# Leftover-key attention path: probabilities restacked through a DRAM scratch, with stacked values and ones replacing the block-diagonal operands

A Trainium2 kernel in raw Bass, reviewed for correctness before it was run.

## The reference

~~~python
import numpy as np
import jax
import jax.numpy as jnp
def _softmax(x, axis=-1):
    return jax.nn.softmax(x, axis=axis)
def _gelu(x):
    return jax.nn.gelu(x, approximate=True)
def _silu(x):
    return jax.nn.silu(x)
def _sigmoid(x):
    return jax.nn.sigmoid(x)
def _layernorm(x, axis=-1, eps=1e-05):
    m = jnp.mean(x, axis=axis, keepdims=True)
    v = jnp.var(x, axis=axis, keepdims=True)
    return (x - m) / jnp.sqrt(v + eps)
def _scatter_add(tgt, idx, src, axis=0):
    return tgt.at[idx].add(src)
def _segment_sum(src, seg, n):
    return jax.ops.segment_sum(src, seg, n)
kernel_name = 'mk_flamingo_gated_d1_seqx_r2_7b05c7'
def setup_inputs(seed: int=0):
    np.random.seed(seed)
    _w = jnp.asarray
    def _rec_inputs():
        import jax
        import jax.numpy as jnp
        _rk = jax.random.key(seed)
        x = 7.22e-05 + 1 * jax.random.normal(jax.random.fold_in(_rk, 1), (4, 2048, 512), jnp.float32)
        _lenS = 2048 - jax.random.randint(jax.random.fold_in(_rk, 7), (4,), 0, max(1, 2048 // 4) + 1, jnp.int32)
        _lenS2 = 154 - jax.random.randint(jax.random.fold_in(_rk, 8), (4,), 0, max(1, 154 // 4) + 1, jnp.int32)
        _ctx_1024P = jax.random.normal(jax.random.fold_in(_rk, 11), (4, 16, 512), jnp.float32)
        _ctx_1024c = jax.random.dirichlet(jax.random.fold_in(_rk, 511), 0.3 * jnp.ones((16,), jnp.float32), (4, 154))
        _ctx_1024t = jnp.einsum('bsk,bkd->bsd', _ctx_1024c, _ctx_1024P)
        _ctx_1024t = _ctx_1024t * jax.lax.rsqrt(jnp.mean(jnp.square(_ctx_1024t)) + 1e-12) * 0.953939
        ctx_1024 = 4.14335e-05 + 0.999786 * (_ctx_1024t + 0.3 * jax.random.normal(jax.random.fold_in(_rk, 611), (4, 154, 512), jnp.float32))
        _g = jax.random.normal(jax.random.fold_in(_rk, 9001), (2, 1), jnp.float32)
        _g = jnp.sign(_g) * jnp.maximum(jnp.abs(_g), 1.0) + (_g == 0) * 1.0
        g_xattn = _g[0]
        g_ffn = _g[1]
        return (x, ctx_1024, g_xattn, g_ffn)
    x, ctx_1024, g_xattn, g_ffn = _rec_inputs()
    def _L0_xattn_setup():
        import jax, jax.numpy as jnp
        import numpy as np
        N_EMBD = 512
        N_HEAD = 16
        key = jax.random.key(seed)
        ks = jax.random.split(key, 8)
        C = N_EMBD
        s = 1.0 / np.sqrt(C)
        return {'x': jax.random.normal(ks[0], (8, 512, C), jnp.float32), 'encoder_output': jax.random.normal(ks[1], (8, 288, C), jnp.float32), 'Wq': jax.random.normal(ks[2], (C, C), jnp.float32) * s, 'bq': jnp.zeros((C,), jnp.float32), 'Wkv': jax.random.normal(ks[3], (2 * C, C), jnp.float32) * s, 'bkv': jnp.zeros((2 * C,), jnp.float32), 'Wo': jax.random.normal(ks[4], (C, C), jnp.float32) * s, 'bo': jnp.zeros((C,), jnp.float32)}
    _L0_xattn_all = _L0_xattn_setup()
    _L0_xattn_in = {k: v for k, v in _L0_xattn_all.items() if k in ('Wq', 'bq', 'Wkv', 'bkv', 'Wo', 'bo')}
    del _L0_xattn_all
    def _L0_ffn_setup():
        import jax, jax.numpy as jnp
        import numpy as np
        EXP_W, MAN_W = (4, 3)
        EXP_MAC, MAN_MAC = (5, 10)
        B, S, D = (8, 1024, 512)
        H = 4 * D
        def float_quantize(x, exp, man):
            bias = 2 ** (exp - 1) - 1
            min_exp = 1 - bias
            max_val = (2.0 - 2.0 ** (-man)) * 2.0 ** bias
            ax = jnp.abs(x)
            e = jnp.floor(jnp.log2(jnp.where(ax > 0, ax, 1.0)))
            e = jnp.maximum(e, float(min_exp))
            scale = jnp.exp2(e - man)
            q = jnp.round(x / scale) * scale
            q = jnp.where(jnp.abs(q) > max_val, jnp.sign(x) * jnp.inf, q)
            return jnp.where(ax == 0, x, q)
        key = jax.random.key(seed)
        k = jax.random.split(key, 5)
        return {'x': jax.random.normal(k[0], (B, S, D), dtype=jnp.float32), 'w1': jax.random.normal(k[1], (H, D), dtype=jnp.float32) * 0.02, 'b1': jax.random.normal(k[2], (H,), dtype=jnp.float32) * 0.02, 'w2': jax.random.normal(k[3], (D, H), dtype=jnp.float32) * 0.02, 'b2': jax.random.normal(k[4], (D,), dtype=jnp.float32) * 0.02}
    _L0_ffn_all = _L0_ffn_setup()
    _L0_ffn_in = {k: v for k, v in _L0_ffn_all.items() if k in ('w1', 'b1', 'w2', 'b2')}
    del _L0_ffn_all
    return {'x': x, 'ctx_1024': ctx_1024, 'g_xattn': g_xattn, 'g_ffn': g_ffn, 'L0_xattn_Wq': _L0_xattn_in['Wq'], 'L0_xattn_bq': _L0_xattn_in['bq'], 'L0_xattn_Wkv': _L0_xattn_in['Wkv'], 'L0_xattn_bkv': _L0_xattn_in['bkv'], 'L0_xattn_Wo': _L0_xattn_in['Wo'], 'L0_xattn_bo': _L0_xattn_in['bo'], 'L0_ffn_w1': _L0_ffn_in['w1'], 'L0_ffn_b1': _L0_ffn_in['b1'], 'L0_ffn_w2': _L0_ffn_in['w2'], 'L0_ffn_b2': _L0_ffn_in['b2']}
def reference(x, ctx_1024, g_xattn, g_ffn, L0_xattn_Wq, L0_xattn_bq, L0_xattn_Wkv, L0_xattn_bkv, L0_xattn_Wo, L0_xattn_bo, L0_ffn_w1, L0_ffn_b1, L0_ffn_w2, L0_ffn_b2):
    import jax
    import jax.numpy as jnp
    def _L0_xattn_ref(x, encoder_output, Wq, bq, Wkv, bkv, Wo, bo):
        import jax, jax.numpy as jnp
        import numpy as np
        N_EMBD = 512
        N_HEAD = 16
        B, T, C = x.shape
        I = encoder_output.shape[1]
        H, D = (N_HEAD, C // N_HEAD)
        q = jnp.einsum('btc,oc->bto', x, Wq) + bq
        kv = jnp.einsum('bic,oc->bio', encoder_output, Wkv) + bkv
        k, v = (kv[..., :C], kv[..., C:])
        q = q.reshape(B, T, H, D).transpose(0, 2, 1, 3)
        k = k.reshape(B, I, H, D).transpose(0, 2, 1, 3)
        v = v.reshape(B, I, H, D).transpose(0, 2, 1, 3)
        att = jnp.einsum('bhtd,bhid->bhti', q, k) * (1.0 / np.sqrt(D))
        att = jax.nn.softmax(att, axis=-1)
        y = jnp.einsum('bhti,bhid->bhtd', att, v)
        y = y.transpose(0, 2, 1, 3).reshape(B, T, C)
        return jnp.einsum('btc,oc->bto', y, Wo) + bo
    def _L0_ffn_ref(x, w1, b1, w2, b2):
        import jax, jax.numpy as jnp
        import numpy as np
        EXP_W, MAN_W = (4, 3)
        EXP_MAC, MAN_MAC = (5, 10)
        B, S, D = (8, 1024, 512)
        H = 4 * D
        def float_quantize(x, exp, man):
            bias = 2 ** (exp - 1) - 1
            min_exp = 1 - bias
            max_val = (2.0 - 2.0 ** (-man)) * 2.0 ** bias
            ax = jnp.abs(x)
            e = jnp.floor(jnp.log2(jnp.where(ax > 0, ax, 1.0)))
            e = jnp.maximum(e, float(min_exp))
            scale = jnp.exp2(e - man)
            q = jnp.round(x / scale) * scale
            q = jnp.where(jnp.abs(q) > max_val, jnp.sign(x) * jnp.inf, q)
            return jnp.where(ax == 0, x, q)
        h = jax.nn.relu(jnp.einsum('bsd,hd->bsh', x, w1) + b1)
        hq = float_quantize(h, EXP_W, MAN_W)
        wq = float_quantize(w2, EXP_W, MAN_W)
        bq = float_quantize(b2, EXP_MAC, MAN_MAC)
        out = jnp.einsum('bsh,dh->bsd', hq, wq) + bq
        out = float_quantize(out, EXP_MAC, MAN_MAC)
        return out
    x = x + jnp.tanh(g_xattn[0]) * _L0_xattn_ref(_layernorm(x, axis=-1), ctx_1024, L0_xattn_Wq, L0_xattn_bq, L0_xattn_Wkv, L0_xattn_bkv, L0_xattn_Wo, L0_xattn_bo)
    x = x + jnp.tanh(g_ffn[0]) * _L0_ffn_ref(_layernorm(x, axis=-1), L0_ffn_w1, L0_ffn_b1, L0_ffn_w2, L0_ffn_b2)
    return x
_drawn_inputs = setup_inputs
def setup_inputs(seed=0):
    import zlib
    import numpy as np
    out = dict(_drawn_inputs(seed))
    spreads = {'L0_xattn_bq': (0.0, 0.498), 'L0_xattn_bkv': (0.0, 0.1), 'L0_xattn_bo': (0.0, 0.1)}
    factors = {'L0_ffn_b1': 4.458, 'L0_ffn_b2': 3.458}
    for name, (base, spread) in spreads.items():
        noise = np.random.default_rng([zlib.crc32(name.encode()), seed]).standard_normal(out[name].shape)
        drawn = base * np.exp(spread * noise) if base else spread * noise
        out[name] = jnp.asarray(drawn.astype(out[name].dtype))
    for name, factor in factors.items():
        out[name] = (out[name] * factor).astype(out[name].dtype)
    return out
~~~

## The kernel before

This version passed the check below.

Parts that the change does not touch are left out, as marked.

~~~python
from contextlib import ExitStack
import concourse.bass as bass
from concourse import mybir
F32 = mybir.dt.float32
F16 = mybir.dt.float16
F8 = mybir.dt.float8e4
U32 = mybir.dt.uint32
ALU = mybir.AluOpType
ACT = mybir.ActivationFunctionType
AX = mybir.AxisListType
ABSMAX = bass.bass_isa.ReduceOp.absmax
P = 128
C = 512
KT = C // P
NH, DH = 16, 32
GH = P // DH
HID = 2048
HT = HID // P
TILES = 4
CHUNK = TILES * P
DMA = 16
STACK = 3
HALF_COLS = CHUNK // 2
PASSES = ((0, 0), (0, 1), (1, 0))
XS = 256.0
LN_EPS = 1e-5
TINY = 1e-30
PROB_LOG = 4.1588830833596715
SHIFT = 2.0 ** 14
Q_LOG, K_LOG = 10, 12
W_LOG = 13
PERIOD = 28
XLOAD_AT = [-40, -38, -36, -34]
LN1_STAT_AT = [-33, -30, -27, -24]
LN1_APPLY_AT = [-32, -29, -26, -23]
XSPLIT_AT = [-31, -28, -25, -22]
XTURN_AT = [-30, -27, -24, -21]
Q_AT = [-12, -10, -8, -6]
STACK_AT = [-8, -2]
MAX_AT = [-10, -9, -8, -7, -6, -5, -4, -3, 2, 3, 4, 5, 6, 7, 8, 9]
SHIFT_AT = [-3, 9]
FIRST_MAX_AT = [-10, -9, -8, -7, -6, -5, -4, -3, -2, -1, 0, 1, 2, 3, 4, 5]
FIRST_SHIFT_AT = [-3, 5]
KBLK_AT = [-18]
KST_AT = [-16, -2]
VBLK_AT = [-24]
LEFT_AT = [0, 7, 14, 21]
MAIN_AT = [7 * m + 1 + h for m in range(KT) for h in range(GH)]
VALUE_AT = [7, 14, 21, 28]
NORMAL_AT = [7, 8, 14, 15, 21, 22, 28, 29]
SPLIT_Y_AT = [9, 16, 23, 30]
RELOAD_AT = [28, 29, 30, 31]
RESID_AT = [30, 31, 32, 33]
O_AT = [33, 34, 35, 36]
LN2_AT = [34, 35, 36, 37]
X2TURN_AT = [35, 36, 37, 38]
HIDDEN_AT = [41, 42, 43, 45, 47, 49, 51, 52, 53, 54, 55, 56, 57, 58, 59, 60]
FFN_AT = [65, 66, 67, 68]
STORE_AT = [66, 67, 68, 69]
FIRST, LAST = -10, 70
KV_STEPS = {4: [-10, -9, -8, -7], 5: [-6, -5, -4, -3], 6: [-2, -2, -1, -1], 7: [0, 0, 1, 1],
            8: [2, 2, 3, 3], 9: [4, 4, 5, 5], 10: [6, 7, 8, 9], 11: [10, 11, 12, 13], 12: [14, 15, 16, 17]}
WQ_HI, WQ_LO = {0: 0}, {0: 6}
W1_LATE = {2: 7}
W1_SUM = {2: 9}
W_FOLD = {0: 10}
WO_HI, WO_LO = {0: 11}, {0: 12}
# ... lines 68 to 71 left out
def build(nc, x, ctx_t, g_xattn, g_ffn, wq_t, bq, wk_t, bk, wv_t, bv, wo_t, bo, w1_t, b1, w2_t, b2, out):
    NB, NK = ctx_t.shape[2], ctx_t.shape[3]
    NCH = x.shape[0] // CHUNK
    CPB = NCH // NB
    LEFT = NK - P
    KW = P + DH
    HALF = NB // 2 * NK
    HK = 2 * NK
    x_dram = x.rearrange("(n p) d -> n p d", p=P)
    out_dram = out.rearrange("(n p) d -> n p d", p=P)
    with ExitStack() as es:
        def sb(name, shape, dt):
            return es.enter_context(nc.sbuf_tensor(name, shape, dt))
        def sem(name):
            return es.enter_context(nc.semaphore(name))
        w1 = sb("w1", [P, 4, 2, KT, C], F16)
        w2 = sb("w2", [P, HT, C], F8)
        wq = sb("wq", [P, 2, KT, C], F16)
        wo = sb("wo", [P, 2, KT, C], F16)
        kst = sb("kst", [P, 2, KT, NB * NK], F16)
        kcat = sb("kcat", [P, NH, KW], F16)
        kblk = sb("kblk", [P, KT, GH * NK], F16)
        vmain = sb("vmain", [P, NB, 2, C], F16)
        vleft = sb("vleft", [P, 2, C], F16)
        vblk = sb("vblk", [P, 2, 2, KT, P], F16)
        ones = sb("ones", [P, DH], F16)
        ones_left = sb("ones_left", [P, P], F16)
        qstack = sb("qstack", [P, NH, CHUNK], F16)
        qparts = sb("qparts", [P, 2, KT, CHUNK], F16)
        resid = sb("resid", [P, 2, TILES, C], F32)
        xin = sb("xin", [P, TILES, C], F32)
        x16 = sb("x16", [P, 2, 2, C], F16)
        xT = sb("xT", [P, 2, KT, CHUNK], F16)
        late_a = sb("late_a", [P, 2048], F32)
        late_b = sb("late_b", [P, 2048], F32)
        pmain = sb("pmain", [P, GH, 2, CHUNK], F16)
        pleft = sb("pleft", [P, 2, 2, CHUNK], F16)
        p32 = sb("p32", [P, 2, CHUNK], F32)
        y32 = sb("y32", [P, CHUNK], F32)
        yT = sb("yT", [P, 2, KT, CHUNK], F16)
        xn2 = sb("xn2", [P, C], F32)
        x2_16 = sb("x2_16", [P, 2, 2, C], F16)
        ffn16 = sb("ffn16", [P, C], F16)
        q32 = sb("q32", [P, CHUNK], F32)
        gbo = sb("gbo", [P, C], F32)
        bq2 = sb("bq2", [P, C], F16)
        smax = sb("smax", [P, 2 * GH, TILES], F32)
        neg16 = sb("neg16", [P, 32], F16)
        negT = sb("negT", [P, 2, 32], F16)
        bns = sb("bns", [P, 2, 6], F32)
        mv1 = sb("mv1", [P, TILES, 2], F32)
# ... lines 123 to 129 left out
        gates = sb("gates", [P, 2], F32)
        bias_s = sb("bias_s", [P, 8], F32)
        mag = sb("mag", [P, 32], F32)
        fold_a = sb("fold_a", [P, 32], F32)
        fold_b = sb("fold_b", [P, 8], F32)
        sums = sb("sums", [P, 32], F32)
        amax = sb("amax", [P, 32], F32)
        pw = sb("pw", [P, 8], F32)
        rp = sb("rp", [P, 8], F32)
        ident = sb("ident", [P, P], F32)
        sc = sb("sc", [P, 16], F32)
        wsc = sb("wsc", [P, 4, 2], F32)
        x2T = late_a[:].bitcast(F16).rearrange("p (a k t) -> p a k t", a=2, k=KT)
        hT = late_b[:].bitcast(F8).rearrange("p (j t) -> p j t", j=HT)
        resid_stage = [resid[:, n].rearrange("p t n -> p (t n)") for n in range(2)]
        w2_raw = w2[:].rearrange("p j n -> p (j n)").bitcast(F32)
        wq_raw, wo_raw = late_a[:], resid_stage[1]
        w1_stage = [late_b[:], resid_stage[0], late_a[:], w2_raw]
        w2_stage = resid_stage[1]
        w1_flat = w1[:].rearrange("p q a k n -> p (q a k n)").bitcast(F32)
        WKV, CTX = KT * C, KT * NB * NK
        wk_raw, wv_raw = w1_flat[:, 0:WKV], w1_flat[:, WKV:2 * WKV]
        ctx_raw = w1_flat[:, 2 * WKV:2 * WKV + CTX]
        ctx_left = w1_flat[:, 2 * WKV + CTX:2 * WKV + CTX + KT * NB * LEFT]
        xT_raw = xT[:].rearrange("p a k t -> p (a k t)").bitcast(F32).rearrange("p (k t) -> p k t", k=KT)
        kv_stage = x2_16[:].rearrange("p t a n -> p (t a n)").bitcast(F32)
        bv32 = xn2[:]
        def bank(name):
            return es.enter_context(nc.psum_tensor(name, [P, 512], F32))
        m_ps = es.enter_context(nc.psum_tensor("m_ps", [P, 2, 512], F32))
        s_ps = [bank("s_ps0"), bank("s_ps1")]
        d_ps = bank("d_ps")
        y_ps = bank("y_ps")
        ring = [bank("ring0"), bank("ring1")]
        score_view = m_ps[:, :, 0:HK].rearrange("p a (h k) -> p a h k", h=2)
        x_in = [sem(f"x_in{t}") for t in range(TILES)]
        resid_in = [sem(f"resid_in{t}") for t in range(TILES)]
        stored = [sem(f"stored{t}") for t in range(TILES)]
        stack_in = [sem("stack_in0"), sem("stack_in1")]
        shift_in = [sem("shift_in0"), sem("shift_in1")]
        xt_in = [sem("xt_in0"), sem("xt_in1")]
        x2t_in = [sem("x2t_in0"), sem("x2t_in1")]
        kblk_in, vblk_in = sem("kblk_in"), sem("vblk_in")
        kcat_in = [sem("kcat_in0"), sem("kcat_in1")]
        ln1_bn, ln1_stats, ln1_var, ln1_rs, ln1_done = (sem("ln1_" + n) for n in ("bn", "stats", "var", "rs", "done"))
        ln2_bn, ln2_stats, ln2_var, ln2_rs, ln2_done = (sem("ln2_" + n) for n in ("bn", "stats", "var", "rs", "done"))
        x_hi_done, x_split = sem("x_hi_done"), sem("x_split")
        x2_hi_done, x2_split = sem("x2_hi_done"), sem("x2_split")
        q_done, q_moved, q_hi, q_lo = sem("q_done"), sem("q_moved"), sem("q_hi"), sem("q_lo")
        scored, maxed, negated, shifted = sem("scored"), sem("maxed"), sem("negated"), sem("shifted")
        lifted, exped, prob_lo = sem("lifted"), sem("exped"), sem("prob_lo")
        den_done, inverted = sem("den_done"), sem("inverted")
        valued, y_scaled, y_hi_done, y_lo_done = sem("valued"), sem("y_scaled"), sem("y_hi_done"), sem("y_lo_done")
        o_done, o_moved, resid_ready = sem("o_done"), sem("o_moved"), sem("resid_ready")
        hid_done, hid_moved = sem("hid_done"), sem("hid_moved")
# ... lines 185 to 197 left out
        KV_JOBS = ([("k", m, 0) for m in range(KT)] + [("left", 0, 0), ("v", 0, 0)]
                   + [("k", m, 1) for m in range(KT)] + [("v", b, 0) for b in range(1, NB)])
        EARLY = KT + 2
# ... lines 201 to 215 left out
        def kv_steps(stage_fn, b):
            for n, beats in KV_STEPS.items():
                for k, beat in enumerate(beats):
                    if beat == b:
                        stage_fn(n, k)
        def run_batch(stage_fn, at, b):
            for k, r in enumerate(at):
                c, rest = divmod(b - r, PERIOD)
                if rest == 0 and 0 < c < NCH and c % CPB == 0:
                    stage_fn(c // CPB, k)
        turn_bank = [s_ps[0][:], s_ps[1][:], m_ps[:, 0, :], m_ps[:, 1, :]]
        first_bank = {("kv", 0, 0): y_ps, ("kv", 0, 1): d_ps, ("q", 0, 0): s_ps[0], ("q", 0, 1): s_ps[1]}
        ring_jobs = [("kv", 0, 2), ("kv", 0, 3), ("q", 0, 2), ("q", 0, 3)]
        for beat in range(FIRST, (NCH - 1) * PERIOD + LAST):
# ... lines 230 to 233 left out
        def ring_bank(kind, c, k):
            if (kind, c, k) in first_bank:
                return first_bank[kind, c, k]
            return ring[ring_place[kind, c, k] % 2]
        def group(c, m):
            return c * KT + m
        def unit(c, m, u):
            return group(c, m) * (GH + 1) + u
        def q_stage(c, m):
# ... lines 243 to 247 left out
        def kv_parts(n):
# ... lines 249 to 251 left out
            if kind == "v":
                return [vmain[:, m, a, :] for a in range(2)], P, C
            return [vleft[0:NB * LEFT, a, :] for a in range(2)], NB * LEFT, C
        def key_blocks(b, pair):
            for g in range(GH):
                for r in range(STACK):
                    yield (kcat[DH * r:DH * r + DH, 8 * pair + g:8 * pair + 8:GH, 0:NK],
                           kst[DH * g:DH * g + DH, r % 2, 2 * pair:2 * pair + 2, b * NK:(b + 1) * NK])
        block = es.enter_context(nc.Block())
        @block.sync
        def _(sp):
# ... lines 263 to 268 left out
            def turn_x(c, t):
                if t == 0:
                    sp.wait_ge(q_done, c * KT)
                for part, split in enumerate((x_hi_done, x_split)):
                    sp.wait_ge(split, (c - 1) * TILES + t + 1)
                    sp.dma_start_transpose(xT[:, part, :, t * P:t * P + P], x16[:, t % 2, part, :]
                                           ).then_inc(xt_in[t % 2], DMA)
            def turn_x2(c, t):
                if t == 0 and c:
                    sp.wait_ge(hid_done, c * HT)
                if t == 0 and c == 0:
                    sp.wait_ge(w1_ready, W1_ORDER.index(2) + 1)
                for part, split in enumerate((x2_hi_done, x2_split)):
                    sp.wait_ge(split, c * TILES + t + 1)
                    sp.dma_start_transpose(x2T[:, part, :, t * P:t * P + P], x2_16[:, t % 2, part, :]
                                           ).then_inc(x2t_in[t % 2], DMA)
            def lifted_before(c, pair):
                if c:
                    sp.wait_ge(lifted, unit(c - 1, 2 * pair + 2, 0))
            def q_stack(c, pair):
                sp.wait_ge(q_lo, c * KT + 2 * pair + 2)
                lifted_before(c, pair)
                for g in range(GH):
                    for r in range(STACK):
                        sp.dma_start(qstack[DH * r:DH * r + DH, 8 * pair + g:8 * pair + 8:GH, :],
                                     qparts[DH * g:DH * g + DH, r // 2, 2 * pair:2 * pair + 2, :]
                                     ).then_inc(stack_in[pair], DMA)
            def shift_row(c, pair):
# ... lines 297 to 301 left out
            def keys_diagonal(b, k):
# ... lines 303 to 305 left out
                    sp.wait_ge(kv_hi, KT)
                    sp.wait_ge(cleared, 2)
                if b == 2:
                    sp.wait_ge(kv_lo, EARLY + KT)
                for h in range(GH):
                    sp.dma_start(kblk[DH * h:DH * h + DH, :, h * NK:(h + 1) * NK],
                                 kst[DH * h:DH * h + DH, 0, :, b * NK:(b + 1) * NK]).then_inc(kblk_in, DMA)
            def keys_stacked(b, pair):
                if b:
                    lifted_before(b * CPB, pair)
                for dst, src in key_blocks(b, pair):
                    sp.dma_start(dst, src).then_inc(kcat_in[pair], DMA)
            def values_diagonal(b, k):
                if b > 1:
                    sp.wait_ge(valued, (b - 1) * CPB * KT)
                if b == 0:
                    sp.wait_ge(kv_lo, KT + 1)
                for h in range(GH):
                    for a in range(2):
                        sp.dma_start(vblk[DH * h:DH * h + LEFT, b % 2, a, :, DH * h:DH * h + DH],
                                     vleft[LEFT * b:LEFT * b + LEFT, a, :].rearrange("p (m h d) -> p m h d", m=KT, h=GH)[:, :, h, :]
                                     ).then_inc(vblk_in, DMA)
            def reload(c, t):
                if c >= 2:
                    sp.wait_ge(stored[t], (c - 1) * DMA)
                elif t == 0 and c:
                    sp.wait_ge(w2_ready, 4)
                elif t == 0:
                    sp.wait_ge(w1_ready, W1_ORDER.index(1) + 1)
                sp.dma_start(resid[:, c % 2, t, :], x_dram[c * TILES + t]).then_inc(resid_in[t], DMA)
            def store(c, t):
                sp.wait_ge(out_ready, c * TILES + t + 1)
                sp.dma_start(out_dram[c * TILES + t], resid[:, c % 2, t, :]).then_inc(stored[t], DMA)
            def w2_load(n):
# ... lines 340 to 354 left out
                             (gates[:, 1:2], g_ffn.partition_broadcast(P)), (b1_sb[:], b1),
                             (gbo[:], bo.partition_broadcast(P)), (y32[:], b2.partition_broadcast(P))):
                sp.dma_start(dst, src).then_inc(w_in["small"], DMA)
            for t in range(TILES):
                x_load(1, t)
            keys_diagonal(0, 0)
            q_stack(0, 0)
            for beat in range(FIRST, (NCH - 1) * PERIOD + LAST):
                run(lambda c, t: x_load(c, t) if c > 1 else None, XLOAD_AT, beat)
                run(turn_x2, X2TURN_AT, beat)
                run_maxima(shift_row, FIRST_SHIFT_AT, SHIFT_AT, beat)
                run(lambda c, t: turn_x(c, t) if c else None, XTURN_AT, beat)
                run(reload, RELOAD_AT, beat)
                run_batch(keys_diagonal, KBLK_AT, beat)
                run_batch(values_diagonal, VBLK_AT, beat)
                run(lambda c, pair: q_stack(c, pair) if c + pair else None, STACK_AT, beat)
                run_batch(keys_stacked, KST_AT, beat)
                if beat == STACK_AT[1]:
                    values_diagonal(0, 0)
                run(store, STORE_AT, beat)
                once(w2_load, W2_LOAD, beat)
            for t in range(TILES):
                sp.wait_ge(stored[t], NCH * DMA)
        @block.tensor
        def _(pe):
            def product(dst, lhs, rhs, n_k):
                for k in range(n_k):
                    for p, (a, b) in enumerate(PASSES):
                        last = pe.matmul(dst, lhs(a, k), rhs(b, k), start=(k == 0 and p == 0),
                                         stop=(k == n_k - 1 and p == 2))
                return last
            def ring_free(kind, c, k):
                if (kind, c, k) in first_bank or ring_place[kind, c, k] < 2:
# ... lines 388 to 400 left out
            def turn(t):
# ... lines 402 to 404 left out
                for k in range(KT):
                    last = pe.transpose(turn_bank[t][:, k * P:k * P + P], xin[:, t, k * P:k * P + P], ident[:])
                last.then_inc(turned, 1)
            def keys_values(n, k):
                kind, m, h = KV_JOBS[n]
# ... lines 410 to 418 left out
                if kind == "k":
                    cols = k * NB * NK + h * HALF
                    last = pe.matmul(dst[:, 0:HALF], wk_raw[:, k * C + m * P:k * C + m * P + P],
                                     ctx_raw[:, cols:cols + HALF], start=(k == 0), stop=(k == KT - 1))
                elif kind == "v":
                    cols = k * NB * NK + m * NK
                    last = pe.matmul(dst[:], ctx_raw[:, cols:cols + P], wv_raw[:, k * C:k * C + C],
                                     start=(k == 0), stop=(k == KT - 1))
                else:
                    last = pe.matmul(dst[0:NB * LEFT, :], ctx_left[:, k * NB * LEFT:(k + 1) * NB * LEFT],
                                     wv_raw[:, k * C:k * C + C], start=(k == 0), stop=(k == KT - 1))
                if k == KT - 1:
                    last.then_inc(kv_done, 1)
            def first_query(m):
                if m == 0:
# ... lines 434 to 436 left out
                for k in range(KT):
                    last = pe.matmul(ring_bank("q", 0, m)[:], wq_raw[:, k * C + m * P:k * C + m * P + P],
                                     xT_raw[:, k, :], start=(k == 0), stop=(k == KT - 1))
                last.then_inc(q_done, 1)
            def query(c, m):
                ring_free("q", c, m)
# ... lines 443 to 449 left out
            def rank(c, u):
# ... lines 451 to 456 left out
                if u == 0:
                    pe.wait_ge(kblk_in, (c // CPB + 1) * GH * DMA)
                for half in range(2):
                    last = pe.matmul(m_ps[:, half, 0:HK], qparts[:, 0, m, t * P:t * P + P],
                                     kblk[:, m, half * HK:(half + 1) * HK], start=True, stop=True)
                last.then_inc(scored, 1)
            def lift_ready(c, m, u):
                n = unit(c, m, u)
                if n >= 2:
                    pe.wait_ge(exped, n - 1)
                else:
                    pe.wait_ge(q_moved, n + 1)
                if m % 2 == 0 and u == 0:
                    pe.wait_ge(stack_in[m // 2], (c + 1) * GH * STACK * DMA)
                    pe.wait_ge(shift_in[m // 2], (c + 1) * 4 * DMA)
                    pe.wait_ge(kcat_in[m // 2], (c // CPB + 1) * GH * STACK * DMA)
            def lift_left(c, m):
                lift_ready(c, m, 0)
                dst = s_ps[unit(c, m, 0) % 2]
                for h in range(GH):
                    last = pe.matmul(dst[DH * h:DH * h + DH, :], kcat[0:97, GH * m + h, P:KW],
                                     qstack[0:97, GH * m + h, :], start=True, stop=True)
                last.then_inc(lifted, 1)
            def lift_main(c, k):
                m, h = divmod(k, GH)
                lift_ready(c, m, 1 + h)
                pe.matmul(s_ps[unit(c, m, 1 + h) % 2][:], kcat[0:97, GH * m + h, 0:P],
                          qstack[0:97, GH * m + h, :], start=True, stop=True).then_inc(lifted, 1)
            def value(c, m):
                g, b = group(c, m), c // CPB
                pe.wait_ge(prob_lo, unit(c, m, GH) + 1)
                if g:
                    pe.wait_ge(inverted, 2 * g)
                if m == 0:
                    pe.wait_ge(vblk_in, (b + 1) * 2 * GH * DMA)
                    pe.wait_ge(kv_lo, EARLY if b == 0 else len(KV_JOBS))
                if g == 0:
                    pe.wait_ge(kv_moved, 2)
                for part in range(2):
                    for h in range(GH):
                        pe.matmul(d_ps[DH * h:DH * h + DH, :], ones[:], pmain[:, h, part, :],
                                  start=(part == 0), stop=False)
                    for h in range(GH):
                        last = pe.matmul(d_ps[DH * h:DH * h + DH, :], ones_left[:, DH * h:DH * h + DH],
                                         pleft[:, g % 2, part, :], start=False, stop=(part == 1))
                last.then_inc(den_done, 1)
                if g:
                    pe.wait_ge(y_scaled, 2 * g)
                for p, (a, q) in enumerate(PASSES):
                    for h in range(GH):
                        head = GH * m + h
                        pe.matmul(y_ps[DH * h:DH * h + DH, :], vmain[:, b, a, DH * head:DH * head + DH],
                                  pmain[:, h, q, :], start=(p == 0), stop=False)
                    for h in range(GH):
                        last = pe.matmul(y_ps[DH * h:DH * h + DH, :], vblk[:, b % 2, a, m, DH * h:DH * h + DH],
                                         pleft[:, g % 2, q, :], start=False, stop=(p == 2))
                last.then_inc(valued, 1)
            def project(c, t):
                if t == 0:
                    pe.wait_ge(y_lo_done, (c + 1) * KT)
                    if c == 0:
                        pe.wait_ge(wo_ready, 1)
                ring_free("o", c, t)
                product(ring_bank("o", c, t)[:], lambda a, k: yT[:, a, k, t * P:t * P + P],
                        lambda b, k: wo[:, b, k, :], KT).then_inc(o_done, 1)
            def hidden(c, j):
                if j == 0:
                    for landed in x2t_in:
# ... lines 525 to 530 left out
            def ffn_out(c, t):
# ... lines 532 to 536 left out
                for j in range(HT):
                    last = pe.matmul(ring_bank("f", c, t)[:], hT[:, j, t * P:t * P + P], w2[:, j, :],
                                     start=(j == 0), stop=(j == HT - 1))
                last.then_inc(ffn_done, 1)
            for t in range(TILES):
                turn(t)
# ... lines 543 to 558 left out
        def _(act):
            def flat(ap):
                return ap.rearrange("p k n -> p (k n)")
            def keys_values(n):
                act.wait_ge(kv_moved, n + 1)
                parts, rows, cols = kv_parts(n)
                nc.scalar.copy(parts[0], kv32(n)[0:rows, 0:cols]).then_inc(kv_hi, 1)
            def move_turned(t):
                act.wait_ge(turned, t + 1)
# ... lines 568 to 592 left out
            def w2_part(n):
# ... lines 594 to 596 left out
                nc.scalar.activation(w2[:, 4 * n:4 * n + 4, :].rearrange("p k n -> p (k n)"),
                                     w2_stage, ACT.Copy, saturate=False).then_inc(w2_ready, 1)
            def wo_hi(n):
                act.wait_ge(scaled, 2)
                nc.scalar.activation(flat(wo[:, 0]), wo_raw, ACT.Identity, scale=sc[:, 10:11]).then_inc(wo_hi_done, 1)
            def exps(c, m, u, dst):
                n = unit(c, m, u)
                act.wait_ge(lifted, n + 1)
                nc.scalar.activation(dst, s_ps[n % 2][:], ACT.Exp, bias=prob_log[:, 0:1], scale=sc[:, 7:8])
                if n >= 2:
                    act.wait_ge(prob_lo, n - 1)
                nc.scalar.activation(p32[:, n % 2, :], s_ps[n % 2][:], ACT.Exp, bias=prob_log[:, 0:1],
                                     scale=sc[:, 7:8]).then_inc(exped, 1)
            def exp_left(c, m):
                if group(c, m) >= 2:
                    act.wait_ge(valued, group(c, m) - 1)
                exps(c, m, 0, pleft[:, group(c, m) % 2, 0, :])
            def exp_main(c, k):
                m, h = divmod(k, GH)
                if group(c, m):
                    act.wait_ge(valued, group(c, m))
                exps(c, m, 1 + h, pmain[:, h, 0, :])
            def relu(c, j):
                act.wait_ge(hid_done, c * HT + j + 1)
                if j == 0:
                    if c:
                        act.wait_ge(ffn_done, c * TILES)
                    else:
                        act.wait_ge(w1_ready, W1_ORDER.index(0) + 1)
                nc.scalar.activation(hT[:, j, :], ring_bank("h", c, j)[:], ACT.Relu, bias=b1_sb[:, j:j + 1],
                                     scale=wsc[:, j // 4, 1:2], saturate=False).then_inc(hid_moved, 1)
            def x_hi(c, t):
                act.wait_ge(ln1_done, c * TILES + t + 1)
# ... lines 630 to 639 left out
            def query_hi(c, m):
                act.wait_ge(q_moved, c * KT + m + 1)
                if c:
                    act.wait_ge(scored, (c - 1) * 16 + 4 * m + 4)
                    act.wait_ge(stack_in[m // 2], c * GH * STACK * DMA)
                nc.scalar.copy(qparts[:, 0, m, :], q_stage(c, m)).then_inc(q_hi, 1)
            def y_hi(c, m):
                act.wait_ge(y_scaled, 2 * group(c, m) + 2)
                if c and m == 0:
                    act.wait_ge(o_done, c * TILES)
# ... lines 650 to 683 left out
        def _(dve):
            steps = [0]
            def link(ins):
                steps[0] += 1
                ins.then_inc(chain, 1)
# ... lines 689 to 707 left out
            def lo_of(src, hi, dst, scale, hi_sem, n, done):
                dve.wait_ge(hi_sem, n)
                nc.vector.scalar_tensor_tensor(dst, src, scale, hi, ALU.mult, ALU.subtract).then_inc(done, 1)
            def flat(ap):
                return ap.rearrange("p k n -> p (k n)")
            def kv_scales():
# ... lines 714 to 782 left out
            def normalise(c, k):
                m, half = divmod(k, 2)
                g, cols = group(c, m), slice(half * HALF_COLS, (half + 1) * HALF_COLS)
                if half == 0:
                    dve.wait_ge(den_done, g + 1)
                    if g:
                        dve.wait_ge(y_lo_done, g)
                    else:
                        dve.wait_ge(q_lo, KT)
                nc.vector.reciprocal(y32[:, cols], d_ps[:, cols]).then_inc(inverted, 1)
                dve.wait_ge(inverted, 2 * g + half + 1)
                dve.wait_ge(valued, g + 1)
                nc.vector.tensor_tensor(y32[:, cols], y_ps[:, cols], y32[:, cols], ALU.mult).then_inc(y_scaled, 1)
            def finish(c, t):
                dve.wait_ge(ffn_done, c * TILES + t + 1)
# ... lines 798 to 827 left out
                dve.wait_ge(o_moved, c * TILES + t + 1)
                statistics(tile_, 1, mv2[:, t, :], ln2_bn, ln2_stats, c * TILES + t + 1)
            def ln2_apply(c, t):
                dve.wait_ge(ln2_rs, c * TILES + t + 1)
                if c + t:
                    dve.wait_ge(x2_split, c * TILES + t)
                nc.vector.tensor_scalar(xn2[:], resid[:, c % 2, t, :], mv2[:, t, 0:1], rs2[:, t, 1:2],
                                        ALU.subtract, ALU.mult).then_inc(ln2_done, 1)
            nc.vector.memset(prob_log[:], PROB_LOG)
            nc.vector.memset(mag[:], 0.0)
            nc.vector.memset(sums[:], 0.0)
            nc.vector.memset(kcat[0:97, :, P:KW], 0.0)
            link(nc.vector.memset(ones_left[:], 0.0))
            nc.vector.memset(kcat[96:97, :, 0:NK], SHIFT).then_inc(cleared, 1)
            for h in range(GH):
                nc.vector.memset(ones_left[DH * h:DH * h + LEFT, DH * h:DH * h + DH], 1.0)
            for t in range(TILES + 1):
                if t < TILES:
                    if t:
                        dve.wait_ge(ln1_stats, t)
                    ln1_stat(0, t)
                if t:
                    ln1_apply(0, t - 1)
            for n, (name, src) in enumerate((("ctx", ctx_raw), ("wk", wk_raw), ("wv", wv_raw))):
                dve.wait_ge(w_in[name], DMA)
                magnitude(2 + n, src)
            dve.wait_ge(w_in["wq"], DMA)
            magnitude(0, wq_raw)
# ... lines 856 to 866 left out
            nc.vector.tensor_scalar(gbo[:], gbo[:], sc[:, 8:9], None, ALU.mult)
            link(nc.vector.tensor_copy(bq2[:], y32[:]))
            for m in range(KT):
                query_out(0, m)
            for beat in range(FIRST, (NCH - 1) * PERIOD + LAST):
# ... lines 872 to 884 left out
                once(w1_lo_part, W1_LO, beat)
        @block.gpsimd
        def _(pool):
            def keys_values(n):
                pool.wait_ge(kv_hi, n + 1)
                parts, rows, cols = kv_parts(n)
                nc.gpsimd.tensor_tensor(parts[1], kv32(n)[0:rows, 0:cols], parts[0], ALU.subtract).then_inc(kv_lo, 1)
            def probs(c, m, u, part):
                n = unit(c, m, u)
                pool.wait_ge(exped, n + 1)
                nc.gpsimd.tensor_tensor(part[:, 1, :], p32[:, n % 2, :], part[:, 0, :], ALU.subtract
                                        ).then_inc(prob_lo, 1)
            def probs_left(c, m):
                probs(c, m, 0, pleft[:, group(c, m) % 2])
            def probs_main(c, k):
                m, h = divmod(k, GH)
                probs(c, m, 1 + h, pmain[:, h])
            def query_lo(c, m):
                pool.wait_ge(q_hi, c * KT + m + 1)
                nc.gpsimd.tensor_tensor(qparts[:, 1, m, :], q_stage(c, m), qparts[:, 0, m, :], ALU.subtract
                                        ).then_inc(q_lo, 1)
            def y_lo(c, m):
                pool.wait_ge(y_hi_done, group(c, m) + 1)
                nc.gpsimd.tensor_tensor(yT[:, 1, m, :], y32[:], yT[:, 0, m, :], ALU.subtract).then_inc(y_lo_done, 1)
            def x_lo(c, t):
                pool.wait_ge(x_hi_done, (c - 1) * TILES + t + 1)
                nc.gpsimd.tensor_tensor(x16[:, t % 2, 1, :], xin[:, t, :], x16[:, t % 2, 0, :], ALU.subtract
                                        ).then_inc(x_split, 1)
            def x2_lo(c, t):
                pool.wait_ge(x2_hi_done, c * TILES + t + 1)
                nc.gpsimd.tensor_tensor(x2_16[:, t % 2, 1, :], xn2[:], x2_16[:, t % 2, 0, :], ALU.subtract
                                        ).then_inc(x2_split, 1)
            def add_bias(c, t):
                pool.wait_ge(resid_in[t], (c + 1) * DMA)
                tile_ = resid[:, c % 2, t, :]
                nc.gpsimd.tensor_tensor(tile_, tile_, gbo[:], ALU.add).then_inc(resid_ready, 1)
            def inverse_deviation(mv, rs, own, done, count):
                nc.gpsimd.tensor_scalar(rs[:, 0:1], mv[:, 1:2], LN_EPS, XS ** -2, ALU.add, ALU.mult
                                        ).then_inc(own, 1)
                pool.wait_ge(own, count)
                nc.gpsimd.tensor_tensor(rs[:, 1:2], rs[:, 0:1], minus_half[:], ALU.pow).then_inc(done, 1)
            def ln1_inverse(c, t):
                pool.wait_ge(ln1_stats, c * TILES + t + 1)
                inverse_deviation(mv1[:, t, :], rs1[:, t, :], ln1_var, ln1_rs, c * TILES + t + 1)
            def ln2_inverse(c, t):
                pool.wait_ge(ln2_stats, c * TILES + t + 1)
                inverse_deviation(mv2[:, t, :], rs2[:, t, :], ln2_var, ln2_rs, c * TILES + t + 1)
            nc.gpsimd.memset(minus_half[:], -0.5)
            nc.gpsimd.memset(ident[:], 0.0).then_inc(ident_zero, 1)
            pool.wait_ge(ident_zero, 1)
            nc.gpsimd.affine_select(out=ident[:], in_=ident[:], compare_op=ALU.not_equal, fill=1.0, base=0,
                                    pattern=[[-1, P]], channel_multiplier=1).then_inc(ident_done, 1)
            for t in range(TILES):
                ln1_inverse(0, t)
            nc.gpsimd.memset(kblk[:].rearrange("p m n -> p (m n)").bitcast(F32), 0.0)
            nc.gpsimd.memset(vblk[:].rearrange("p b a m n -> p (b a m n)").bitcast(F32), 0.0)
            nc.gpsimd.memset(ones[:], 1.0).then_inc(cleared, 1)
            pool.wait_ge(w_in["ctx"], DMA)
            nc.gpsimd.tensor_copy(ctx_left.rearrange("p (k b n) -> p k b n", k=KT, b=NB),
                                  ctx_raw.rearrange("p (k b n) -> p k b n", k=KT, b=NB)[:, :, :, P:NK]
                                  ).then_inc(left_ready, 1)
            for n in range(KT):
                keys_values(n)
            for m in range(KT):
                query_lo(0, m)
            for beat in range(FIRST, (NCH - 1) * PERIOD + LAST):
                run(probs_left, LEFT_AT, beat)
                run(probs_main, MAIN_AT, beat)
# ... lines 953 to 960 left out
def kernel(x, ctx_1024, g_xattn, g_ffn, L0_xattn_Wq, L0_xattn_bq, L0_xattn_Wkv, L0_xattn_bkv, L0_xattn_Wo,
# ... lines 962 to 971 left out
    B, S, D = x.shape
# ... lines 973 to 990 left out
    arrays["wo_t"] = arrays["wo_t"].reshape(P, KT * C)
    nc = bacc.Bacc("TRN2", target_bir_lowering=False, num_devices=1)
    args = {n: nc.dram_tensor("in_" + n, a.shape, mybir.dt.from_np(a.dtype), kind="ExternalInput").ap()
            for n, a in arrays.items()}
    out = nc.dram_tensor("out_x", (B * S, D), F32, kind="ExternalOutput").ap()
# ... lines 996 to 999 left out
~~~

## The change

Each head has 26 keys beyond the first 128. Their probabilities used to be multiplied by block-diagonal operands (`vblk`, `ones_left`), one matmul per head and per hi/lo pass. The change writes the probabilities of a group to the DRAM scratch `left_rows` and reads them back as `pstack`, with the hi, lo and hi copies in three 32-row blocks. `vstack` holds the matching value parts hi, hi and lo, so a single 96-row matmul per head covers all three passes and one more per head covers the denominator. `pleft` becomes single-buffered, because the outgoing DMA releases it early.

~~~diff
--- before.py
+++ after.py
@@ -45,8 +45,10 @@
 KST_AT = [-16, -2]
 VBLK_AT = [-24]
 LEFT_AT = [0, 7, 14, 21]
 MAIN_AT = [7 * m + 1 + h for m in range(KT) for h in range(GH)]
+LEFT_AWAY_AT = [2, 9, 16, 23]
+LEFT_BACK_AT = [3, 10, 17, 24]
 VALUE_AT = [7, 14, 21, 28]
 NORMAL_AT = [7, 8, 14, 15, 21, 22, 28, 29]
 SPLIT_Y_AT = [9, 16, 23, 30]
 RELOAD_AT = [28, 29, 30, 31]
@@ -92,11 +94,12 @@
         kcat = sb("kcat", [P, NH, KW], F16)
         kblk = sb("kblk", [P, KT, GH * NK], F16)
         vmain = sb("vmain", [P, NB, 2, C], F16)
         vleft = sb("vleft", [P, 2, C], F16)
-        vblk = sb("vblk", [P, 2, 2, KT, P], F16)
         ones = sb("ones", [P, DH], F16)
-        ones_left = sb("ones_left", [P, P], F16)
+        vstack = sb("vstack", [P, 2, C], F16)
+        ones_stack = sb("ones_stack", [P, DH], F16)
+        pstack = sb("pstack", [P, GH, CHUNK], F16)
         qstack = sb("qstack", [P, NH, CHUNK], F16)
         qparts = sb("qparts", [P, 2, KT, CHUNK], F16)
         resid = sb("resid", [P, 2, TILES, C], F32)
         xin = sb("xin", [P, TILES, C], F32)
@@ -104,9 +107,9 @@
         xT = sb("xT", [P, 2, KT, CHUNK], F16)
         late_a = sb("late_a", [P, 2048], F32)
         late_b = sb("late_b", [P, 2048], F32)
         pmain = sb("pmain", [P, GH, 2, CHUNK], F16)
-        pleft = sb("pleft", [P, 2, 2, CHUNK], F16)
+        pleft = sb("pleft", [P, 2, CHUNK], F16)
         p32 = sb("p32", [P, 2, CHUNK], F32)
         y32 = sb("y32", [P, CHUNK], F32)
         yT = sb("yT", [P, 2, KT, CHUNK], F16)
         xn2 = sb("xn2", [P, C], F32)
@@ -138,8 +141,9 @@
         rp = sb("rp", [P, 8], F32)
         ident = sb("ident", [P, P], F32)
         sc = sb("sc", [P, 16], F32)
         wsc = sb("wsc", [P, 4, 2], F32)
+        left_rows = nc.dram_tensor("left_rows", (2, P, 2, CHUNK), F16).ap()
         x2T = late_a[:].bitcast(F16).rearrange("p (a k t) -> p a k t", a=2, k=KT)
         hT = late_b[:].bitcast(F8).rearrange("p (j t) -> p j t", j=HT)
         resid_stage = [resid[:, n].rearrange("p t n -> p (t n)") for n in range(2)]
         w2_raw = w2[:].rearrange("p j n -> p (j n)").bitcast(F32)
@@ -168,9 +172,10 @@
         stack_in = [sem("stack_in0"), sem("stack_in1")]
         shift_in = [sem("shift_in0"), sem("shift_in1")]
         xt_in = [sem("xt_in0"), sem("xt_in1")]
         x2t_in = [sem("x2t_in0"), sem("x2t_in1")]
-        kblk_in, vblk_in = sem("kblk_in"), sem("vblk_in")
+        kblk_in, vstack_in = sem("kblk_in"), sem("vstack_in")
+        left_away, left_back = sem("left_away"), sem("left_back")
         kcat_in = [sem("kcat_in0"), sem("kcat_in1")]
         ln1_bn, ln1_stats, ln1_var, ln1_rs, ln1_done = (sem("ln1_" + n) for n in ("bn", "stats", "var", "rs", "done"))
         ln2_bn, ln2_stats, ln2_var, ln2_rs, ln2_done = (sem("ln2_" + n) for n in ("bn", "stats", "var", "rs", "done"))
         x_hi_done, x_split = sem("x_hi_done"), sem("x_split")
@@ -314,18 +319,30 @@
                 if b:
                     lifted_before(b * CPB, pair)
                 for dst, src in key_blocks(b, pair):
                     sp.dma_start(dst, src).then_inc(kcat_in[pair], DMA)
-            def values_diagonal(b, k):
+            def values_stacked(b, k):
                 if b > 1:
                     sp.wait_ge(valued, (b - 1) * CPB * KT)
                 if b == 0:
                     sp.wait_ge(kv_lo, KT + 1)
-                for h in range(GH):
-                    for a in range(2):
-                        sp.dma_start(vblk[DH * h:DH * h + LEFT, b % 2, a, :, DH * h:DH * h + DH],
-                                     vleft[LEFT * b:LEFT * b + LEFT, a, :].rearrange("p (m h d) -> p m h d", m=KT, h=GH)[:, :, h, :]
-                                     ).then_inc(vblk_in, DMA)
+                for r in range(STACK):
+                    sp.dma_start(vstack[DH * r:DH * r + LEFT, b % 2, :], vleft[LEFT * b:LEFT * b + LEFT, r // 2, :]
+                                 ).then_inc(vstack_in, DMA)
+            def left_out(c, m):
+                g = group(c, m)
+                sp.wait_ge(prob_lo, unit(c, m, 0) + 1)
+                if g >= 2:
+                    sp.wait_ge(left_back, (g - 1) * STACK * DMA)
+                sp.dma_start(left_rows[g % 2], pleft[:]).then_inc(left_away, DMA)
+            def left_in(c, m):
+                g = group(c, m)
+                sp.wait_ge(left_away, (g + 1) * DMA)
+                if g:
+                    sp.wait_ge(valued, g)
+                rows = left_rows[g % 2].rearrange("(h k) a n -> a k h n", h=GH)
+                for r in range(STACK):
+                    sp.dma_start(pstack[DH * r:DH * r + DH], rows[r % 2]).then_inc(left_back, DMA)
             def reload(c, t):
                 if c >= 2:
                     sp.wait_ge(stored[t], (c - 1) * DMA)
                 elif t == 0 and c:
@@ -363,15 +380,17 @@
                 run(lambda c, t: x_load(c, t) if c > 1 else None, XLOAD_AT, beat)
                 run(turn_x2, X2TURN_AT, beat)
                 run_maxima(shift_row, FIRST_SHIFT_AT, SHIFT_AT, beat)
                 run(lambda c, t: turn_x(c, t) if c else None, XTURN_AT, beat)
+                run(left_out, LEFT_AWAY_AT, beat)
+                run(left_in, LEFT_BACK_AT, beat)
                 run(reload, RELOAD_AT, beat)
                 run_batch(keys_diagonal, KBLK_AT, beat)
-                run_batch(values_diagonal, VBLK_AT, beat)
+                run_batch(values_stacked, VBLK_AT, beat)
                 run(lambda c, pair: q_stack(c, pair) if c + pair else None, STACK_AT, beat)
                 run_batch(keys_stacked, KST_AT, beat)
                 if beat == STACK_AT[1]:
-                    values_diagonal(0, 0)
+                    values_stacked(0, 0)
                 run(store, STORE_AT, beat)
                 once(w2_load, W2_LOAD, beat)
             for t in range(TILES):
                 sp.wait_ge(stored[t], NCH * DMA)
@@ -487,30 +506,32 @@
                 pe.wait_ge(prob_lo, unit(c, m, GH) + 1)
                 if g:
                     pe.wait_ge(inverted, 2 * g)
                 if m == 0:
-                    pe.wait_ge(vblk_in, (b + 1) * 2 * GH * DMA)
+                    pe.wait_ge(vstack_in, (b + 1) * STACK * DMA)
                     pe.wait_ge(kv_lo, EARLY if b == 0 else len(KV_JOBS))
                 if g == 0:
                     pe.wait_ge(kv_moved, 2)
+                pe.wait_ge(left_back, (g + 1) * STACK * DMA)
                 for part in range(2):
                     for h in range(GH):
                         pe.matmul(d_ps[DH * h:DH * h + DH, :], ones[:], pmain[:, h, part, :],
                                   start=(part == 0), stop=False)
-                    for h in range(GH):
-                        last = pe.matmul(d_ps[DH * h:DH * h + DH, :], ones_left[:, DH * h:DH * h + DH],
-                                         pleft[:, g % 2, part, :], start=False, stop=(part == 1))
+                for h in range(GH):
+                    last = pe.matmul(d_ps[DH * h:DH * h + DH, :], ones_stack[0:96, :], pstack[0:96, h, :],
+                                     start=False, stop=True)
                 last.then_inc(den_done, 1)
                 if g:
                     pe.wait_ge(y_scaled, 2 * g)
                 for p, (a, q) in enumerate(PASSES):
                     for h in range(GH):
                         head = GH * m + h
                         pe.matmul(y_ps[DH * h:DH * h + DH, :], vmain[:, b, a, DH * head:DH * head + DH],
                                   pmain[:, h, q, :], start=(p == 0), stop=False)
-                    for h in range(GH):
-                        last = pe.matmul(y_ps[DH * h:DH * h + DH, :], vblk[:, b % 2, a, m, DH * h:DH * h + DH],
-                                         pleft[:, g % 2, q, :], start=False, stop=(p == 2))
+                for h in range(GH):
+                    head = GH * m + h
+                    last = pe.matmul(y_ps[DH * h:DH * h + DH, :], vstack[0:96, b % 2, DH * head:DH * head + DH],
+                                     pstack[0:96, h, :], start=False, stop=True)
                 last.then_inc(valued, 1)
             def project(c, t):
                 if t == 0:
                     pe.wait_ge(y_lo_done, (c + 1) * KT)
@@ -607,11 +628,11 @@
                     act.wait_ge(prob_lo, n - 1)
                 nc.scalar.activation(p32[:, n % 2, :], s_ps[n % 2][:], ACT.Exp, bias=prob_log[:, 0:1],
                                      scale=sc[:, 7:8]).then_inc(exped, 1)
             def exp_left(c, m):
-                if group(c, m) >= 2:
-                    act.wait_ge(valued, group(c, m) - 1)
-                exps(c, m, 0, pleft[:, group(c, m) % 2, 0, :])
+                if group(c, m):
+                    act.wait_ge(left_away, group(c, m) * DMA)
+                exps(c, m, 0, pleft[:, 0, :])
             def exp_main(c, k):
                 m, h = divmod(k, GH)
                 if group(c, m):
                     act.wait_ge(valued, group(c, m))
@@ -836,12 +857,12 @@
             nc.vector.memset(prob_log[:], PROB_LOG)
             nc.vector.memset(mag[:], 0.0)
             nc.vector.memset(sums[:], 0.0)
             nc.vector.memset(kcat[0:97, :, P:KW], 0.0)
-            link(nc.vector.memset(ones_left[:], 0.0))
+            link(nc.vector.memset(ones_stack[:], 0.0))
             nc.vector.memset(kcat[96:97, :, 0:NK], SHIFT).then_inc(cleared, 1)
-            for h in range(GH):
-                nc.vector.memset(ones_left[DH * h:DH * h + LEFT, DH * h:DH * h + DH], 1.0)
+            for r in range(2):
+                nc.vector.memset(ones_stack[DH * r:DH * r + LEFT, :], 1.0)
             for t in range(TILES + 1):
                 if t < TILES:
                     if t:
                         dve.wait_ge(ln1_stats, t)
@@ -894,9 +915,9 @@
                 pool.wait_ge(exped, n + 1)
                 nc.gpsimd.tensor_tensor(part[:, 1, :], p32[:, n % 2, :], part[:, 0, :], ALU.subtract
                                         ).then_inc(prob_lo, 1)
             def probs_left(c, m):
-                probs(c, m, 0, pleft[:, group(c, m) % 2])
+                probs(c, m, 0, pleft[:])
             def probs_main(c, k):
                 m, h = divmod(k, GH)
                 probs(c, m, 1 + h, pmain[:, h])
             def query_lo(c, m):
@@ -936,9 +957,9 @@
                                     pattern=[[-1, P]], channel_multiplier=1).then_inc(ident_done, 1)
             for t in range(TILES):
                 ln1_inverse(0, t)
             nc.gpsimd.memset(kblk[:].rearrange("p m n -> p (m n)").bitcast(F32), 0.0)
-            nc.gpsimd.memset(vblk[:].rearrange("p b a m n -> p (b a m n)").bitcast(F32), 0.0)
+            nc.gpsimd.memset(vstack[:].rearrange("p b n -> p (b n)").bitcast(F32), 0.0)
             nc.gpsimd.memset(ones[:], 1.0).then_inc(cleared, 1)
             pool.wait_ge(w_in["ctx"], DMA)
             nc.gpsimd.tensor_copy(ctx_left.rearrange("p (k b n) -> p k b n", k=KT, b=NB),
                                   ctx_raw.rearrange("p (k b n) -> p k b n", k=KT, b=NB)[:, :, :, P:NK]
~~~

## The check

The check is the build for the chip, then a run in the instruction-level simulator with its race detector on. The run must end, and the outputs must be finite and agree with the reference within bounds. The ways it can end:

A. it passes
B. a data race: two accesses to the same memory (SBUF, PSUM or DRAM) that nothing orders, a PSUM bank conflict among them
C. a semaphore race: a wait that different increments can meet, or an increment or clear that is not ordered with a wait and can change what the wait sees
D. deadlock or hang: instructions wait on each other for ever, whether the build finds the cycle, the simulator stops, or the run times out
E. NaN or inf turns up in an output or on the way
F. wrong values: finite, but they differ from the reference by more than the check allows
G. a read of memory that was never written or still holds another tile's data, or an access out of bounds
H. the build refuses the kernel: no space, an operand or instruction that the hardware rules do not allow, or a check of the builder such as low-precision accumulation
I. the chip stops the program with an error

## The review, before the run

**`pleft`, now a single buffer.** ACT writes part 0, Pool writes part 1, and the only reader left is the `left_out` DMA.
- That DMA waits `prob_lo >= unit(c, m, 0) + 1`. Pool runs its units in order (beats 7m, then 7m+1 to 7m+4), so both parts are written.
- Reuse waits `left_away >= group*DMA` in `exp_left`. Exactly one 16-count has been issued per earlier group, and `left_out(g)` cannot start before `exp_left(g)`.
- Pool's next write follows ACT through `exped`. Safe.
- The dropped `valued` wait was already implied by `exp_main` of the previous group.

**`left_rows`, two DRAM slots.** `left_in(g)` waits `left_away >= (g+1)*DMA`. `left_out(g)` rewrites slot g%2 after `left_back >= (g-1)*48`, which is every read through group g-2. Safe.

**`pstack`, a single buffer.** `left_in(g)` waits `valued >= g`. That is incremented by the last `y_ps` matmul of group g-1, after the `d_ps` matmuls that also read `pstack`. PE waits `left_back >= (g+1)*48`. Safe.

**`left_back`, shared by DMAs.** The Trainium skill's page on DMA warns that two transfers in flight on one semaphore can fill each other's count.
- `left_in(g)` is issued only after `valued >= g`, and PE reaches that only after seeing g*48. The groups' increments therefore never mix.
- At `left_out(2)` the 48 was complete before the DMAs of `left_in(1)` were issued.

**`vstack`.** Three DMAs per batch match `(b+1) * STACK * DMA`.
- Pool's memset precedes `kv_lo` KT+1, which the first load awaits. That count also covers the `left` job.
- Batch b reuses its slot after `valued >= (b-1)*16`, which is all of batch b-2.
- By the time batch b+1 loads, SP has passed `left_in` waits that imply PE consumed batch b's count.

**Deadlock.** SP now blocks on PE and Pool, so beats matter.
- `left_out` at 7m+2 waits on Pool at 7m.
- `left_in` at 7m+3 waits on `value` of the previous group at 7m.
- `value` of this group at 7m+7 waits on 7m+3.
- `exp_left` at 7m waits on SP at 7m-5.

All new edges point backwards in beats. Several visible PE waits on SP also point backwards: `shift_in` 9 against 14 (5 in the first chunk), `stack_in` -2 against 14, x2 turn 38 against 41, `kblk_in` -18 against -10. The chunk boundary holds too: `left_in(c,0)` at 28c+3 needs `value(c-1,3)` at 28c. The hidden w2 schedule is the one part not visible.

**Layout.** `"(h k) a n -> a k h n"` gives (32, 4, 512) after `rows[r % 2]`, matching `pstack[DH*r:DH*r+DH]`. Probability parts are r%2 = hi, lo, hi. Value parts are r//2 = hi, hi, lo. That reproduces `PASSES`. Columns `DH*head` match the old `(m h d)` split.

**Denominator.** `ones_stack` is 1 on rows 0–25 and 32–57 only, so the second hi copy is not counted.

**Padding and unwritten reads.** `kcat` columns 154–159 are zero in all 97 rows, so rows 26–31 of each hi block hold exp(`PROB_LOG`), about 64, and those of the lo block only the small remainder. These finite values meet zeros in `vstack` and `ones_stack`. The three DMAs fill all 96 `pstack` rows, and `vstack` is cleared first.

**PSUM.** Each head's quadrant gets one `start` from its first main matmul. The 96-row matmuls use `start=False, stop=True` on the same region. By the Trainium skill's PSUM page the cleared zero region is bank × quadrant, so heads do not disturb each other. A long contraction into a 32-row output already exists in `lift_left` (97 rows).

**Space.** The removed and resized buffers took 8448 bytes per partition and their replacements take 8256. Two semaphores are added. The largest count is 64*48 = 3072, equal to that of `stack_in`.

**Least trusted:** SP's new blocking waits in `left_in`, together with the `left_back` wait in `left_out`.

A 88%, B 3%, C 3%, D 3%, E 0.5%, F 1%, G 0.5%, H 1%, I 0%

Forecast: A.

## The result

The version passed the check. It also gave the right result on a Trainium2 chip.

## Why

The check passed and a Trainium2 run was right. No run with a part left out is shown, so the reasons below come from the code. Each slip named is not run.

**One `pleft` for all groups.** ACT writes part 0, Pool reads it and writes part 1, and `left_out` is now the last reader. It starts after `sp.wait_ge(prob_lo, unit(c, m, 0) + 1)`. ACT overwrites the tile only after `act.wait_ge(left_away, group(c, m) * DMA)`, which is every earlier outgoing copy.

**Two slots of `left_rows`.** Write then read is ordered by `sp.wait_ge(left_away, (g + 1) * DMA)`. Read then rewrite is ordered by `sp.wait_ge(left_back, (g - 1) * STACK * DMA)`. That is 48 per group, so it covers every group up to g-2, the last one that read slot g%2. The two beat lists matter too: `left_out` at 7m+2 precedes `left_in` at 7m+3 in SP's program. With the two exchanged, SP would wait for a DMA standing later in its own stream and never reach it.

**One `pstack`.** PE reads it for the denominator and then for the values. `valued` is raised by the last value matmul, after both. `sp.wait_ge(valued, g)` therefore guards the overwrite, and `pe.wait_ge(left_back, (g + 1) * STACK * DMA)` guards the read. A guard on `den_done` instead would not itself cover the value matmuls.

**Counts on a shared semaphore.** Three DMAs per group raise `left_back`. An early increment of group g cannot stand in for a late one of group g-1. `left_in(g)` is issued only after `valued >= g`, and PE gets there only after seeing g*48. The same chain covers the wait in `left_out(g)`: its (g-1)*48 was complete before `left_in(g-1)` was issued.

**Folding three passes into 96 rows.** `rows[r % 2]` gives probability parts hi, lo, hi. `vleft[..., r // 2, :]` gives value parts hi, hi, lo. The block products are hi·hi, lo·hi and hi·lo, exactly `PASSES`. Using `r // 2` on both sides would give hi·hi twice and lo·lo, with the cross terms missing.

**The denominator.** `for r in range(2)` puts ones in rows 0–25 and 32–57 only. A third block of ones would count the hi part twice.

**Padding rows.** `kcat` columns 154–159 stay zero in all 97 rows, so their score is 0 and their exponential is exp(`PROB_LOG`), about 64. The ones fill `LEFT` rows, not `DH`. Filling all 32 would add six such rows, about 384, to every sum. `vstack` is cleared before its DMAs, so rows 26–31 of each 32-row block hold zero and not unwritten memory.

**PSUM.** The first main matmul of each quadrant carries `start`. The 96-row matmuls follow with `start=False, stop=True` in the same quadrant.

**Not settled.** The schedule of `w2_load` and several other waits lie in lines left out. That SP's new blocking waits close no cycle with them is shown by the pass, not by the printed code. Nothing shown tells whether the change made the kernel faster.

## On a chip

A simulator pass alone would leave real DMA timing open: the Trainium skill's page "DMA: Bandwidth & Descriptors" says a DMA's engines finish independently and only the full count means the data has landed. The code waits for full counts on `left_away` and `left_back`, and the one chip run reported was right. Its speed is not shown.

## The review in hindsight

The forecast was right. The step that decided it was the treatment of `left_back`: "`left_in(g)` is issued only after `valued >= g`, and PE reaches that only after seeing g*48." That closes the shared count, the single `pstack` and the wait in `left_out` with one chain. The layout step, hi, lo, hi against hi, hi, lo, and the denominator step answered the main wrong-value risks. The unwritten-read case was closed by the three DMAs that fill all 96 `pstack` rows and by the clearing of `vstack`; the padding figure of about 64 showed that the padding rows are finite.

The deadlock step compared beats for the new edges and for several visible waits of PE on SP. It called the w2 schedule "the one part not visible", which says too little: other lines that may hold waits are left out as well.

No flaw that changes the forecast shows. Calling the `left_out` DMA the only reader left of `pleft` overlooks Pool, which reads part 0, but the wait on `prob_lo` covers that read. One reason could be plainer: the dropped `valued` wait in `exp_left` is described as already implied by `exp_main`. More simply, PE no longer reads `pleft`, so the wait has nothing left to protect.

## What to carry to other kernels

When a buffer goes from two slots to one, list its readers again and find the wait that covers the last of them; here the reader changed from PE to a DMA, and the guard changed with it. When several DMAs share one semaphore and a wait takes less than their total, show that the earlier count was seen complete before the next DMAs are issued. When passes are folded into one longer contraction, write out the part held by each row block on both operands, and check what the padding rows multiply.
